# A change to a kernel

A Trainium2 kernel in raw Bass for eight cores. Each change is traced through the code before it is run; then its result is given, and at the end why.

## The inputs

From the reference program:

~~~python
kernel_name = 'mk_prb_d1_jaxref_2048_a8fe0f'
def setup_inputs(seed: int = 0):
    np.random.seed(seed)
    _w = jnp.asarray
    def _L0_attn_setup():
        import jax, jax.numpy as jnp
        import numpy as np
        D_MODEL = 2048
        N_HEADS = 16
        D_K = D_MODEL // N_HEADS
        EPS = 1e-06
        key = jax.random.key(seed)
        ks = jax.random.split(key, 9)
        s = 1.0 / np.sqrt(D_MODEL)
        return {'x': jax.random.normal(ks[0], (4, 4096, D_MODEL), dtype=jnp.float32), 'Wq': jax.random.normal(ks[1], (D_MODEL, D_MODEL), dtype=jnp.float32) * s, 'bq': jnp.zeros((D_MODEL,), dtype=jnp.float32), 'Wk': jax.random.normal(ks[2], (D_MODEL, D_MODEL), dtype=jnp.float32) * s, 'bk': jnp.zeros((D_MODEL,), dtype=jnp.float32), 'Wv': jax.random.normal(ks[3], (D_MODEL, D_MODEL), dtype=jnp.float32) * s, 'bv': jnp.zeros((D_MODEL,), dtype=jnp.float32), 'Wo': jax.random.normal(ks[4], (D_MODEL, D_MODEL), dtype=jnp.float32) * s, 'bo': jnp.zeros((D_MODEL,), dtype=jnp.float32)}
    _L0_attn_in = _L0_attn_setup()
    def _L0_ffn_setup():
        import jax, jax.numpy as jnp
        import numpy as np
        HIDDEN = 2048
        INTER = 5504
        LUT_SIZE = 16
        def _ghost_linear(x, idx, lut):
            w = lut[idx]
            return jnp.einsum('bsh,oh->bso', x, w)
        key = jax.random.key(seed)
        k_x, k_lut, k_g, k_u, k_d = jax.random.split(key, 5)
        x = jax.random.normal(k_x, (2, 4096, HIDDEN), dtype=jnp.float32)
        lut = jax.random.normal(k_lut, (LUT_SIZE,), dtype=jnp.float32) * 0.02
        gate_idx = jax.random.randint(k_g, (INTER, HIDDEN), 0, LUT_SIZE, dtype=jnp.int32)
        up_idx = jax.random.randint(k_u, (INTER, HIDDEN), 0, LUT_SIZE, dtype=jnp.int32)
        down_idx = jax.random.randint(k_d, (HIDDEN, INTER), 0, LUT_SIZE, dtype=jnp.int32)
        return {'x': x, 'lut': lut, 'gate_idx': gate_idx, 'up_idx': up_idx, 'down_idx': down_idx}
    _L0_ffn_in = _L0_ffn_setup()
    _d = {
        "L0_attn_x": _L0_attn_in["x"],
        "L0_attn_Wq": _L0_attn_in["Wq"],
        "L0_attn_bq": _L0_attn_in["bq"],
        "L0_attn_Wk": _L0_attn_in["Wk"],
        "L0_attn_bk": _L0_attn_in["bk"],
        "L0_attn_Wv": _L0_attn_in["Wv"],
        "L0_attn_bv": _L0_attn_in["bv"],
        "L0_attn_Wo": _L0_attn_in["Wo"],
        "L0_attn_bo": _L0_attn_in["bo"],
        "L0_ffn_lut": _L0_ffn_in["lut"],
        "L0_ffn_gate_idx": _L0_ffn_in["gate_idx"],
        "L0_ffn_up_idx": _L0_ffn_in["up_idx"],
        "L0_ffn_down_idx": _L0_ffn_in["down_idx"],
    }
    _x0 = _d["L0_attn_x"]
    _d["L0_attn_x"] = jax.random.normal(jax.random.fold_in(jax.random.key(seed), 1), (2, 4096, 2048), dtype=_x0.dtype)
    del _x0
    return _d
~~~

## The kernel

This version passes the check below. Parts that the changes do not touch are left out, as marked.

~~~python
import contextlib
import numpy as np
import ml_dtypes
import concourse.bass as bass
import concourse.mybir as mybir
from concourse.bass_utils import run_bass_kernel_spmd
F32 = mybir.dt.float32
BF16 = mybir.dt.bfloat16
I8 = mybir.dt.int8
I32 = mybir.dt.int32
U16 = mybir.dt.uint16
U8 = mybir.dt.uint8
AF = mybir.ActivationFunctionType
ALU = mybir.AluOpType
D = 2048
H = 16
S = 4096
T = 1024
NT = 32
OT = 8
DC = 16
IC = 43
NG = 2 * IC
NK = 3 * IC
NU = 4 * NT
NS = 3
WCH = 16
NW3 = 6
LN_EPS = 1e-5
Z_EPS = 1e-6
def unit(u):
    if u < 32:
        return u % 8, u // 8
    return 8 + (u - 32) // 4, (u - 32) % 4
def first_unit(t):
    return t if t < OT else 32 + 4 * (t - OT)
def vec_pairs(k):
    if k < 56:
        return 0 if k % 8 in (0, 3, 6) else 1
    if k < 64:
        return 1
    if k < 96:
        return 2 if k % 4 == 3 else 1
    return 1 if k % 4 == 3 else 2
def act_planes(k):
    return 8 - vec_pairs(k)
def ring_no(k, i):
    return 7 * k + (i - 1, i, i if i < VEC2 else i + 1)[vec_pairs(k)]
def min_needs(k, m):
    return PL0[k] + (m + 2, m + 1, m + 1 if m < VEC2 else m)[vec_pairs(k)]
VEC2 = 2
PL0 = [0]
for _k in range(NK):
    PL0.append(PL0[-1] + act_planes(_k))
PL_ALL = PL0[NK]
def planes_by_unit():
    out, n = [], PL_PRO
    for u in range(NU):
        if u >= 4:
            n += 1 if u < 7 else (4 if u % 5 == 0 else 3)
        out.append(n)
    return out
PL_PRO = 4
KW = 8
PL_A = planes_by_unit()
PL_Q = [PL_A[-1] + 13 * (g + 1) // 8 for g in range(2 * H)]
KS = 0
while PL0[KS + 2] <= PL_Q[-1]:
    KS += 2
PL_G = [PL_Q[-1] + 6 * (ic + 1) + (ic + 1) // 8 for ic in range(IC)]
PL_D = [PL_G[-1] + 40 + 45 * q for q in range(4)]
NCH = WCH + IC
NEV = NCH - 8 - (WCH - 1) + 1
def tile_at(planes):
    return max(k for k in range(NK + 1) if PL0[k] <= planes)
PRE_K = [tile_at(PL_G[-1]) + d for d in (2, 9, 16, 23)]
KA = tile_at(PL_A[NU - 7]) + 2
def gi_sync(k):
    return k < KW + 2 or KA <= k < KS + 2
def gi_count(k):
    return sum(1 for i in range(k % 2, k + 1, 2) if gi_sync(i) == gi_sync(k))
GRP = [(0, 3), (3, 3), (6, 3), (9, 3), (12, 2), (14, 2)]
def build():
    nc = bass.Bass("TRN2", target_bir_lowering=False, dynamic_dma_scratch_size=4096)
    xb = nc.dram_tensor("xb", [S, D], F32, kind="ExternalInput").ap()
    wk = nc.dram_tensor("wk", [4, 128, DC * 512], F32, kind="ExternalInput").ap()
    wv = nc.dram_tensor("wv", [4, 128, DC * 512], F32, kind="ExternalInput").ap()
    wq = nc.dram_tensor("wq", [4, 128, DC * 512], F32, kind="ExternalInput").ap()
    wo = nc.dram_tensor("wo", [4, 128, WCH * 512], F32, kind="ExternalInput").ap()
    bk = nc.dram_tensor("bk", [128, D], F32, kind="ExternalInput").ap()
    bv = nc.dram_tensor("bv", [128, D], F32, kind="ExternalInput").ap()
    bq = nc.dram_tensor("bq", [128, H], F32, kind="ExternalInput").ap()
    bo = nc.dram_tensor("bo", [128, D], F32, kind="ExternalInput").ap()
    gidx = nc.dram_tensor("gidx", [NK, 128, 2 * D], I8, kind="ExternalInput").ap()
    lut16 = nc.dram_tensor("lut16", [1, 16], F32, kind="ExternalInput").ap()
    dkc = nc.dram_tensor("dkc", [128, NT], F32, kind="ExternalInput").ap()
    epc = nc.dram_tensor("epc", [128, OT], F32, kind="ExternalInput").ap()
    eye_in = nc.dram_tensor("eye_in", [128, 128], BF16, kind="ExternalInput").ap()
    y = nc.dram_tensor("y", [T, D], F32, kind="ExternalOutput").ap()
    wh = nc.dram_tensor("wh", [NK, 128, D], BF16, kind="Internal").ap()
    es = contextlib.ExitStack()
    with es:
        def sb(stack, name, shape, dt):
            return stack.enter_context(nc.sbuf_tensor(name, shape, dt))
        def ps(name, shape, dt):
            return es.enter_context(nc.psum_tensor(name, shape, dt))
        def sem(name):
            return es.enter_context(nc.semaphore(name))
        eye_sb = sb(es, "eye_sb", [128, 128], BF16)
# ... lines 110 to 138 left out
        w3r = [sb(es, f"w3r{i}", [128, D], BF16) for i in range(NW3)]
# ... lines 140 to 142 left out
        wdec = [sb(es, f"wdec{i}", [128, D], U16) for i in range(2)]
# ... lines 144 to 152 left out
        ktmp = sb(esA, "ktmp", [128, 512], F32)
# ... lines 154 to 165 left out
        QT = sb(esQ, "QT", [128, H, T], BF16)
        OTs = sb(esQ, "OTs", [128, H, T], BF16)
# ... lines 168 to 170 left out
        aO = sb(esQ, "aO", [128, D], BF16)
# ... lines 172 to 190 left out
        kvb = [ps(f"kvb{i}", [128, 512], F32) for i in range(5)]
        pp = [ps(f"pp{i}", [128, 512], F32) for i in range(2)]
        with nc.psum_tensor("ps_t", [128, 8, 128], BF16) as ps_t:
            pass
        ps_o = ps("ps_o", [128, 512], F32)
        bank = kvb + pp
        qbank = [pp[0], ps_o, pp[1]]
        obank = [pp[1], ps_o]
        kbank = [pp[0], kvb[2], kvb[3]]
        kpair = [pp[0], ps_o]
        ps_u = kvb[4][:].bitcast(BF16).rearrange("p (a b) -> p a b", a=8)
        rbank = [b[:].bitcast(BF16).rearrange("p (a b) -> p a b", a=8) for b in (pp[1], ps_o)]
        dbank = [kvb[4], pp[0], pp[1], ps_o, kvb[0], kvb[1], kvb[2], kvb[3]]
        s_lut = sem("s_lut")
        s_eye = sem("s_eye")
        s_dk = sem("s_dk")
        s_bq = sem("s_bq")
        s_bk0 = sem("s_bk0")
# ... lines 209 to 232 left out
        s_ke = sem("s_ke")
# ... lines 234 to 238 left out
        s_pl = sem("s_pl")
        s_mn = sem("s_mn")
        s_wh = [sem(f"s_wh{i}") for i in range(2)]
        s_kvs = sem("s_kvs")
        s_q = sem("s_q")
        s_qe = sem("s_qe")
        s_z = sem("s_z")
        s_oe = sem("s_oe")
        s_ot = sem("s_ot")
        s_oT = sem("s_oT")
        s_wr = [sem(f"s_wr{i}") for i in range(3)]
        s_g = sem("s_g")
        s_u = sem("s_u")
        s_si = sem("s_si")
        s_h = sem("s_h")
        s_wos = [sem(f"s_wos{i}") for i in range(3)]
        s_w3 = [sem(f"s_w3{i}") for i in range(NW3)]
        s_ch = sem("s_ch")
        s_d = sem("s_d")
# ... lines 258 to 261 left out
        def x_slot(t):
            return t % 4 if t < OT else 0
        def x_round(t):
            return t // 4 + 1 if t < OT else 3 + (t - OT)
        def xn_slot(t):
            return t % 3 if t < OT else 0
        def xT(t, dc):
            if t < OT:
                return xown[:, dc, t * 128 : (t + 1) * 128]
            return xmid[t % 2][:, dc, :]
        def xT_half(t, g):
            return xown[:, g * 8 : (g + 1) * 8, t * 128 : (t + 1) * 128]
        def dec_idx(eng, k):
            if k >= 2:
                eng.wait_ge(s_pl, PL0[k - 1])
                if vec_pairs(k - 2):
                    eng.wait_ge(s_mn, 7 * (k - 2) + (1, 1, VEC2 + 1)[vec_pairs(k - 2)])
            eng.dma_start(out=gi[k % 2][:], in_=gidx[k, :, :]).then_inc((s_gis if gi_sync(k) else s_gi)[k % 2], 16)
        def dec_out(eng, k):
            eng.wait_ge(s_mn, 7 * (k + 1))
            eng.dma_start(out=wh[k, :, :], in_=wdec[k % 2][:].bitcast(BF16)).then_inc((s_whs if k < KS else s_wh)[k % 2], 16)
        def wh_done(eng, k):
            if k < KS:
                eng.wait_ge(s_whs[k % 2], 16 * (k // 2 + 1))
            else:
                eng.wait_ge(s_wh[k % 2], 16 * ((k - KS) // 2 + 1))
        act_at = [0, 0]
        def dec_act(scalar, upto):
            while PL0[act_at[0]] + act_at[1] < min(upto, PL_ALL):
                k, i = act_at
                if i == 0:
                    scalar.wait_ge(s_e, k + 1)
                if i == 0 and vec_pairs(k) == 0:
                    if k >= 2:
                        wh_done(scalar, k - 2)
                    out = wdec[k % 2]
                else:
                    n = ring_no(k, i)
                    if n >= NS:
                        scalar.wait_ge(s_mn, n - NS + 1)
                    out = pln[n % NS]
                p = i if vec_pairs(k) else (i + 7) % 8
                scalar.activation(out[:], gi[k % 2][:].bitcast(BF16), AF.Abs, bias=bi8[:, p : p + 1],
                                  scale=sc8[:, p : p + 1]).then_inc(s_pl, 1)
                act_at[1] += 1
                if act_at[1] == act_planes(k):
                    act_at[0], act_at[1] = k + 1, 0
        def dec_code(vector, k):
            w32 = gi[k % 2][:].bitcast(I32)
            vector.wait_ge((s_gis if gi_sync(k) else s_gi)[k % 2], 16 * gi_count(k))
            vector.tensor_scalar(w32, w32, 0x0E010E01, 0x30003000, ALU.bitwise_and,
                                 ALU.bitwise_or).then_inc(s_e, 1)
        def dec_pair(vector, k, i, w):
            vector.drain()
            vector.tensor_scalar(w[:].bitcast(I32), gi[k % 2][:].bitcast(I32), swi[:, i : i + 1], None,
                                 ALU.bitwise_xor)
            vector.drain()
            vector.tensor_scalar(w[:], w[:], hi[:, i : i + 1], lo[:, i : i + 1], ALU.mult, ALU.max)
        dve_at = [0]
        def dec_dve(vector, upto):
            while dve_at[0] < 7 * NK:
                k, m = divmod(dve_at[0], 7)
                need = min_needs(k, m)
                if need > upto:
                    return
                if m == 4 and k + 1 < NK:
                    dec_code(vector, k + 1)
                if m == 6 and k + 1 < NK and vec_pairs(k + 1):
                    if k >= 1:
                        wh_done(vector, k - 1)
                    dec_pair(vector, k + 1, 7, wdec[(k + 1) % 2])
                if m == VEC2 and vec_pairs(k) == 2:
                    dec_pair(vector, k, 6, pln[(7 * k + m) % NS])
                else:
                    vector.wait_ge(s_pl, need)
                if m > 0 or vec_pairs(k):
                    vector.drain()
                vector.tensor_tensor(wdec[k % 2][:], wdec[k % 2][:], pln[(7 * k + m) % NS][:],
                                     ALU.min).then_inc(s_mn, 1)
                dve_at[0] += 1
        def ln_root(scalar, t):
            scalar.wait_ge(s_var, t + 1)
            scalar.activation(sdev[:], mv[:, 1:2], AF.Sqrt, bias=lneps[:, 0:1]).then_inc(s_sq, 1)
        def ln_stats(vector, t):
            x_t = xts[x_slot(t)]
            vector.wait_ge(s_x[x_slot(t)], 16 * x_round(t))
            for c in range(4):
                vector.bn_stats(st6[:, c, :], x_t[:, c * 512 : (c + 1) * 512])
            vector.drain()
            vector.bn_aggr(mv[:], st6[:])
            vector.drain().then_inc(s_var, 1)
        def ln_scale(vector, t):
            vector.wait_ge(s_sq, t + 1)
            if t >= 2:
                vector.wait_ge(s_xn, 2 * (t - 1))
            r = rstd[:, t % 2 : t % 2 + 1]
            vector.reciprocal(r, sdev[:])
            vector.drain()
            vector.scalar_tensor_tensor(nbias[:, t % 2 : t % 2 + 1], mv[:, 0:1], -1.0, r,
                                        ALU.mult, ALU.mult).then_inc(s_rs, 1)
        def ln_norm_act(scalar, t):
            x_t, xn = xts[x_slot(t)], xns[xn_slot(t)]
            scalar.wait_ge(s_rs, t + 1)
            if t >= 3:
                scalar.wait_ge(s_t, 2 * (t - 2))
            for g in range(2):
                scalar.activation(xn[:, g * 1024 : (g + 1) * 1024],
                                  x_t[:, g * 1024 : (g + 1) * 1024], AF.Identity,
                                  bias=nbias[:, t % 2 : t % 2 + 1],
                                  scale=rstd[:, t % 2 : t % 2 + 1]).then_inc(s_xn, 1)
        def own_evict_a(scalar, t):
            scalar.wait_ge(s_t, 2 * t + 1)
            scalar.copy(xT_half(t, 0), ps_t[:]).then_inc(s_xa, 1)
        def own_evict_b(eng, t):
            eng.wait_ge(s_t, 2 * t + 2)
            if t < 4:
                i = eng.copy(xT_half(t, 1), ps_u)
            else:
                i = eng.tensor_copy(xT_half(t, 1), ps_u)
            i.then_inc(s_xb, 1)
        def own_pe(tensor, t):
            xn = xns[xn_slot(t)]
            for g in range(2):
                tensor.wait_ge(s_xn, 2 * t + g + 1)
                if t:
                    tensor.wait_ge(s_xb if g else s_xa, t)
                for c in range(8):
                    dc = g * 8 + c
                    i = tensor.transpose((ps_u if g else ps_t)[:, c, :],
                                         xn[:, dc * 128 : (dc + 1) * 128], eye_sb[:])
                i.then_inc(s_t, 1)
        def ln_norm(vector, t):
            x_t, xn = xts[x_slot(t)], xns[xn_slot(t)]
            vector.wait_ge(s_sq, t + 1)
            vector.reciprocal(rstd[:, 0:1], sdev[:])
            vector.drain()
            if t > OT:
                vector.wait_ge(s_xe, 16 * (t - OT))
            for g in range(2):
                vector.tensor_scalar(xn[:, g * 1024 : (g + 1) * 1024],
                                     x_t[:, g * 1024 : (g + 1) * 1024],
                                     mv[:, 0:1], rstd[:, 0:1],
                                     ALU.subtract, ALU.mult).then_inc(s_xn, 1)
        def xT_dma(sync, p):
            sync.wait_ge(s_xn, 2 * p + 2)
            if p >= OT + 2:
                sync.wait_ge(s_v, first_unit(p - 1))
            sync.dma_start_transpose(xmid[p % 2][:], xns[xn_slot(p)][:]).then_inc(s_xe, 16)
        def k_mm(tensor, u, nxt=None):
# ... lines 411 to 416 left out
            else:
                tensor.wait_ge(s_ke, u - 1)
            if t >= OT and j == 0:
                tensor.wait_ge(s_xe, 16 * (t - OT + 1))
            if t == 0 and j > 0:
                tensor.wait_ge(s_wk[j], 64)
            kb = kbank[u % 3] if u < 8 else kpair[u % 2]
            for dc in range(DC):
                if u == 0 and dc % 4 == 0:
                    tensor.wait_ge(s_wk0[dc // 4], 16)
                if nxt is not None and dc == 8:
                    own_pe(tensor, nxt)
                i = tensor.matmul(kb[:], xT(t, dc), wk_bf[:, j, dc, :],
                                  start=(dc == 0), stop=(dc == DC - 1))
            i.then_inc(s_k, 1)
        def v_mm(tensor, u, nxt=None):
            t, j = unit(u)
            if t == 0 and j > 0:
                tensor.wait_ge(s_wv[j], 64)
            if u > 0:
                tensor.wait_ge(s_ve, u)
            for dc in range(DC):
                if u == 0 and dc % 4 == 0:
                    tensor.wait_ge(s_wv0[dc // 4], 16)
                if nxt is not None and dc == 4:
                    own_pe(tensor, nxt)
# ... lines 443 to 445 left out
        def k_evict(vector, u):
            t, j = unit(u)
            kb = kbank[u % 3] if u < 8 else kpair[u % 2]
            vector.wait_ge(s_k, u + 1)
            vector.tensor_tensor(ktmp[:], kb[:], bk_bf[:, j * 512 : (j + 1) * 512], ALU.add)
            vector.drain()
            if u >= 2:
                vector.wait_ge(s_kv, u - 1)
            vector.tensor_scalar(kbuf[u % 2][:], ktmp[:], 0.0, dk_sb[:, t : t + 1],
                                 ALU.max, ALU.mult).then_inc(s_ke, 1)
        def v_evict(scalar, u):
            scalar.wait_ge(s_v, u + 1)
            if u >= 2:
                scalar.wait_ge(s_kv, u - 1)
            scalar.copy(vbuf[u % 2][:, :, 0:128],
                        pp[1][:].rearrange("p (a b) -> p a b", a=4)).then_inc(s_ve, 1)
        def kv_mm(tensor, u):
            t, j = unit(u)
# ... lines 464 to 479 left out
        def kv_evict(vector, h):
            vector.scalar_tensor_tensor(
                KV_sb[:, h, 0:128], bv_sb[:, h * 128 : (h + 1) * 128], ksum[:, h : h + 1],
                kvb[h // 3][:, (h % 3) * 129 : (h % 3) * 129 + 128], ALU.mult, ALU.add)
        def kv_evict_last(vector):
            vector.scalar_tensor_tensor(KV_sb[:, 15, 0:125], bv_sb[:, 1920:2045], ksum[:, 15:16],
                                        kvb[0][:, 387:512], ALU.mult, ALU.add)
            vector.scalar_tensor_tensor(KV_sb[:, 15, 125:128], bv_sb[:, 2045:2048], ksum[:, 15:16],
                                        kvb[1][:, 387:390], ALU.mult, ALU.add)
            vector.tensor_copy(KV_sb[:, :, 128], ksum[:])
        def o_mm(tensor, t, g):
            h0, n = GRP[g]
            if g > 1:
                tensor.wait_ge(s_oe, 6 * t + g - 1)
            elif t > 0:
                tensor.wait_ge(s_oT, 2 * t - 1 + g)
            for i in range(n):
                mm = tensor.matmul(obank[g % 2][:, i * 129 : (i + 1) * 129],
                                   QT[:, h0 + i, t * 128 : (t + 1) * 128], KV_sb[:, h0 + i, :],
                                   start=True, stop=True, skip_group_check=True)
            mm.then_inc(s_z, 1)
        def o_norm(vector, t, g):
            h0, n = GRP[g]
            po = obank[g % 2][:, 0 : 129 * n].rearrange("p (a b) -> p a b", a=n)
            vector.wait_ge(s_z, 6 * t + g + 1)
            if t == 0 and g == 0:
                vector.wait_ge(s_ep, 16)
            vector.tensor_scalar(zz[:, 0:n], po[:, :, 128], epc_sb[:, t : t + 1], None, ALU.add)
            vector.drain()
            vector.reciprocal(zz[:, 0:n], zz[:, 0:n])
            vector.drain()
            if g == 0 and t > 0:
                vector.wait_ge(s_ot, 2 * t)
            vector.tensor_tensor(aO[:, h0 * 128 : (h0 + n) * 128].rearrange("p (a b) -> p a b", a=n),
                                 po[:, :, 0:128], zz[:, 0:n].unsqueeze(2).to_broadcast([128, n, 128]),
                                 ALU.mult).then_inc(s_oe, 1)
        def oT_pe(tensor, t, hf):
            tensor.wait_ge(s_oe, 6 * t + 5 + hf)
            for c in range(8):
                h = hf * 8 + c
                i = tensor.transpose(rbank[hf][:, c, :], aO[:, h * 128 : (h + 1) * 128], eye_sb[:])
            i.then_inc(s_ot, 1)
        def oT_evict(vector, t, hf):
            vector.wait_ge(s_ot, 2 * t + hf + 1)
            vector.tensor_copy(OTs[:, hf * 8 : (hf + 1) * 8, t * 128 : (t + 1) * 128],
                               rbank[hf]).then_inc(s_oT, 1)
        def wo_free(n):
            return NEV * (n // 2) + 1 + n % 2
        def w3_wait(eng, n):
            q, ic = divmod(4 * n + 3, IC)
            if ic < IC - 8:
                eng.wait_ge(s_ch, NEV * q + ic + 3)
            else:
                eng.wait_ge(s_d, 8 * (q + 1))
        with nc.Block() as blk:
            @blk.sync
            def _(sync):
                sync.dma_start(out=lut_s[:], in_=lut16).then_inc(s_lut, 16)
                sync.dma_start(out=xts[0][:], in_=xb[0:128, :]).then_inc(s_x[0], 16)
                sync.dma_start(out=eye_sb[:], in_=eye_in).then_inc(s_eye, 16)
                sync.dma_start(out=dk_sb[:], in_=dkc).then_inc(s_dk, 16)
                sync.dma_start(out=xts[1][:], in_=xb[128:256, :]).then_inc(s_x[1], 16)
                for t in (2, 3):
                    sync.dma_start(out=xts[t][:], in_=xb[t * 128 : (t + 1) * 128, :]).then_inc(s_x[t], 16)
                sync.wait_ge(s_wv0[1], 16)
                dec_idx(sync, 0)
                for t in range(4, OT):
                    sync.wait_ge(s_xn, 2 * (t - 3))
                    sync.dma_start(out=xts[t % 4][:],
                                   in_=xb[t * 128 : (t + 1) * 128, :]).then_inc(s_x[t % 4], 16)
                    if t == 5:
                        dec_idx(sync, 1)
                kd = 0
                for u in range(4, NU):
                    p, r = OT + (u - 28) // 4, (u - 28) % 4
                    if u == 12:
                        sync.dma_start(out=bq_sb[:], in_=bq).then_inc(s_bq, 16)
                        sync.dma_start(out=epc_sb[:], in_=epc).then_inc(s_ep, 16)
                        sync.wait_ge(s_xn, 10)
                        sync.dma_start(out=xts[0][:],
                                       in_=xb[OT * 128 : (OT + 1) * 128, :]).then_inc(s_x[0], 16)
                    if u >= 28 and r == 1 and p < NT:
                        xT_dma(sync, p)
                        if p + 1 < NT:
# ... lines 564 to 577 left out
                for k in range(NG):
                    ic, m = divmod(k, 2)
                    wh_done(sync, k)
                    if k == 0:
                        sync.wait_ge(s_kvs, 1)
                    elif k >= 3:
                        p = k - 3
                        if p % 2 == 0:
                            sync.wait_ge(s_g, 2 * (p // 2) + 2)
                        else:
                            sync.wait_ge(s_u, 2 * (p // 2) + 2)
                    sync.dma_start(out=wring[k % 3][:], in_=wh[k, :, :]).then_inc(s_wr[k % 3], 16)
                n3 = 0
                for q in range(4):
                    if q == 0:
                        sync.wait_ge(s_u, NG)
                        sync.wait_ge(s_h, NG)
                    for t in range(8):
                        if q > 0:
                            sync.wait_ge(s_y[t], 16 * q)
                        sync.dma_start(out=xo[t][:],
                                       in_=xb[t * 128 : (t + 1) * 128,
                                              q * 512 : (q + 1) * 512]).then_inc(s_xo[t], 16)
                    last = IC if q == 3 else NW3 + (q * IC + IC - 8 - 4) // 4
                    while n3 < last:
                        if n3 >= NW3:
                            w3_wait(sync, n3 - NW3)
                        k = NG + n3
                        wh_done(sync, k)
                        sync.dma_start(out=w3r[n3 % NW3][:],
                                       in_=wh[k, :, :]).then_inc(s_w3[n3 % NW3], 16)
                        n3 += 1
                    for t in range(8):
                        sync.wait_ge(s_ye, 8 * q + t + 1)
# ... lines 612 to 616 left out
            def _(gpsimd):
# ... lines 618 to 621 left out
                for i in range(2):
                    gpsimd.memset(vbuf[i][:, :, 128:129], 1.0)
                gpsimd.drain().then_inc(s_cst, 1)
                for c in range(4):
                    gpsimd.dma_start(out=wk_bf[:, 0, 4 * c : 4 * c + 4, :],
                                     in_=wk[0, :, c * 2048 : (c + 1) * 2048]).then_inc(s_wk0[c], 16)
                gpsimd.dma_start(out=bk_bf[:, 0:512], in_=bk[:, 0:512]).then_inc(s_bk0, 16)
                for c in range(4):
                    gpsimd.dma_start(out=wv_bf[:, 0, 4 * c : 4 * c + 4, :],
                                     in_=wv[0, :, c * 2048 : (c + 1) * 2048]).then_inc(s_wv0[c], 16)
                for j in range(1, 4):
                    if j == 3:
                        gpsimd.wait_ge(s_xn, 2 * OT)
                    for c in range(4):
                        gpsimd.dma_start(out=wk_bf[:, j, 4 * c : 4 * c + 4, :],
                                         in_=wk[j, :, c * 2048 : (c + 1) * 2048]).then_inc(s_wk[j], 16)
                    if j == 1:
                        gpsimd.dma_start(out=bk_bf[:, 512:2048], in_=bk[:, 512:2048]).then_inc(s_bk, 16)
                    elif j == 3:
                        gpsimd.wait_ge(s_t, 2 * OT)
                    for c in range(4):
                        gpsimd.dma_start(out=wv_bf[:, j, 4 * c : 4 * c + 4, :],
                                         in_=wv[j, :, c * 2048 : (c + 1) * 2048]).then_inc(s_wv[j], 16)
                kd = KW
                for u in range(8, NU):
                    if u >= 124:
                        j = u - 124
                        gpsimd.wait_ge(s_k, u + 1)
                        for c in range(4):
                            gpsimd.dma_start(out=wq_bf[:, j, 4 * c : 4 * c + 4, :],
                                             in_=wq[j, :, c * 2048 : (c + 1) * 2048]).then_inc(s_wq[j], 16)
                    while kd < KS and PL0[kd + 1] <= PL_A[u]:
                        if not gi_sync(kd + 2):
                            dec_idx(gpsimd, kd + 2)
                        kd += 1
                for k in range(KS, NK):
                    if k + 2 < NK:
                        dec_idx(gpsimd, k + 2)
                    dec_out(gpsimd, k)
                    c = k - tile_at(PL_G[36])
                    if 0 <= c < 4:
                        gpsimd.wait_ge(s_oT, 2 * OT)
                        gpsimd.dma_start(out=wos[c // 2][:, c % 2 * 4 : c % 2 * 4 + 4, :],
                                         in_=wo[0, :, c * 2048 : (c + 1) * 2048]).then_inc(s_wos[c // 2], 16)
                    for q in range(4):
                        c = k - PRE_K[q]
                        if q < 3 and 0 <= c < 4:
                            s = 2 * (q + 1) + c // 2
                            if s == 2:
                                gpsimd.wait_ge(s_u, NG)
                            else:
                                gpsimd.wait_ge(s_ch, wo_free(s - 3))
                            gpsimd.dma_start(out=wos[s % 3][:, c % 2 * 4 : c % 2 * 4 + 4, :],
                                             in_=wo[q + 1, :, c * 2048 : (c + 1) * 2048]).then_inc(s_wos[s % 3], 16)
                        if PRE_K[q] <= k < PRE_K[q] + 4:
                            for t in (2 * (k - PRE_K[q]), 2 * (k - PRE_K[q]) + 1):
                                gpsimd.wait_ge(s_xo[t], 16 * (q + 1))
                                gpsimd.dma_start(out=xo[t][:], in_=bo[:, q * 512 : (q + 1) * 512],
                                                 accum_op=ALU.add).then_inc(s_pre[t], 16)
            @blk.scalar
            def _(scalar):
                scalar.wait_ge(s_lut, 16)
                scalar.copy(lut_b[:], lut_s[:]).then_inc(s_lb, 1)
                scalar.wait_ge(s_cst, 1)
                for t in range(2):
                    ln_root(scalar, t)
                    ln_norm_act(scalar, t)
                    own_evict_a(scalar, t)
                    own_evict_b(scalar, t)
                for t in (2, 3):
                    ln_root(scalar, t)
                    ln_norm_act(scalar, t)
                for t in (2, 3):
                    own_evict_a(scalar, t)
                    own_evict_b(scalar, t)
                scalar.wait_ge(s_sc8, 1)
                dec_act(scalar, 2)
                v_evict(scalar, 0)
                dec_act(scalar, 3)
                ln_root(scalar, 4)
                v_evict(scalar, 1)
                ln_norm_act(scalar, 4)
                v_evict(scalar, 2)
                ln_root(scalar, 5)
                own_evict_a(scalar, 4)
                ln_norm_act(scalar, 5)
                v_evict(scalar, 3)
                dec_act(scalar, PL_PRO)
                own_evict_a(scalar, 5)
                for u in range(4, NU):
                    if u in (4, 5):
                        ln_root(scalar, u + 2)
                        ln_norm_act(scalar, u + 2)
                    if u > 28 and u % 4 == 1 and u < NU - 4:
# ... lines 716 to 722 left out
                for ic in range(IC):
                    for h2 in range(2):
                        dec_act(scalar, PL_G[ic] - (4, 2)[h2])
                        scalar.wait_ge(s_g, 2 * ic + h2 + 1)
                        if ic > 0:
                            scalar.wait_ge(s_h, 2 * ic + h2 - 1)
                        scalar.activation(silu[h2][:], bank[(4 * ic + h2) % 6][:],
                                          AF.Silu).then_inc(s_si, 1)
# ... lines 731 to 733 left out
            def _(vector):
# ... lines 735 to 754 left out
                vector.tensor_tensor(swf[:], pr[:, :, 0], pr[:, :, 1], ALU.is_gt)
                vector.drain()
                vector.tensor_copy(swi[:], swf[:])
                vector.drain()
                vector.scalar_tensor_tensor(swt[:], swi[:], 16, swi[:], ALU.logical_shift_left, ALU.bitwise_or)
                vector.drain()
                for i in (6, 7):
                    vector.tensor_scalar(swi[:, i : i + 1], swt[:, i : i + 1],
                                         0x30003000 + i * 0x02000200, None, ALU.bitwise_or)
                vector.drain().then_inc(s_sc8, 1)
                for t in range(4):
                    ln_stats(vector, t)
                    ln_scale(vector, t)
                vector.wait_ge(s_bk0, 16)
                vector.wait_ge(s_dk, 16)
                k_evict(vector, 0)
                vector.drain()
                k_evict(vector, 1)
                dec_code(vector, 0)
                dec_dve(vector, 2)
                ln_stats(vector, 4)
                ln_scale(vector, 4)
                k_evict(vector, 2)
                ln_stats(vector, 5)
                ln_scale(vector, 5)
                k_evict(vector, 3)
                own_evict_b(vector, 4)
                dec_dve(vector, PL_PRO)
                own_evict_b(vector, 5)
                for u in range(4, NU):
                    if u == 8:
# ... lines 786 to 802 left out
                for g in range(2 * H):
# ... lines 804 to 818 left out
                    elif g == 16:
                        kv_evict_last(vector)
                        vector.drain().then_inc(s_kvs, 1)
                    dec_dve(vector, PL_Q[g])
                for ic in range(IC):
                    t, s = divmod(ic - 2, 4)
                    for h2 in range(2):
                        dec_dve(vector, PL_G[ic] - (3, 1)[h2])
                        vector.wait_ge(s_si, 2 * ic + h2 + 1)
                        vector.wait_ge(s_u, 2 * ic + h2 + 1)
                        vector.tensor_tensor(hT[:, ic, h2 * 512 : (h2 + 1) * 512], silu[h2][:],
                                             bank[(4 * ic + 2 + h2) % 6][:], ALU.mult).then_inc(s_h, 1)
                        if 0 <= t < OT:
                            if s < 3:
                                o_norm(vector, t, 2 * s + h2)
                            else:
                                oT_evict(vector, t, h2)
                for q in range(4):
                    dec_dve(vector, PL_D[q] if q < 3 else PL_ALL)
                    for t in range(8):
                        vector.wait_ge(s_d, 8 * q + t + 1)
                        vector.wait_ge(s_pre[t], 16 * (q + 1))
                        vector.tensor_tensor(xo[t][:], dbank[t][:], xo[t][:], ALU.add).then_inc(s_ye, 1)
                        if t % 2:
                            dec_dve(vector, min(PL_D[q] + t, PL_ALL))
            @blk.tensor
            def _(tensor):
                tensor.wait_ge(s_lb, 1)
                tensor.wait_ge(s_cst, 1)
                tensor.matmul(pp[0][:, 0:16], ones_r[:], lut_b[:], start=True, stop=True).then_inc(s_lp, 1)
                tensor.wait_ge(s_eye, 16)
                own_pe(tensor, 0)
# ... lines 851 to 884 left out
                for ic in range(IC):
                    for m in range(2):
                        k = 2 * ic + m
                        tensor.wait_ge(s_wr[k % 3], 16 * (k // 3 + 1))
                        for h2 in range(2):
# ... lines 890 to 892 left out
                            if g >= 6:
                                pic, r = divmod(g - 6, 4)
                                tensor.wait_ge(s_si if r < 2 else s_h, 2 * pic + r % 2 + 1)
                            for dc in range(DC):
                                i = tensor.matmul(bank[g % 6][:], wring[k % 3][:, dc * 128 : (dc + 1) * 128],
                                                  xown[:, dc, h2 * 512 : (h2 + 1) * 512],
                                                  start=(dc == 0), stop=(dc == DC - 1))
                            i.then_inc(s_u if m else s_g, 1)
                            t, s = divmod(ic - 2, 4)
                            if m == 1 and 0 <= t < OT:
                                if s < 3:
                                    o_mm(tensor, t, 2 * s + h2)
                                else:
                                    oT_pe(tensor, t, h2)
                w3_seen = [-1]
                for q in range(4):
                    def mm(t, c):
                        if c < WCH:
                            s = 2 * q + c // 8
                            if c % 8 == 0:
                                tensor.wait_ge(s_wos[s % 3], 32 * (s // 3 + 1))
                            return tensor.matmul(dbank[t][:], OTs[:, c, t * 128 : (t + 1) * 128],
                                                 wos[s % 3][:, c % 8, :], start=(c == 0), stop=False,
                                                 skip_group_check=True)
                        ic = c - WCH
                        n3, r = divmod(q * IC + ic, 4)
                        if n3 > w3_seen[0]:
                            w3_seen[0] = n3
                            tensor.wait_ge(s_w3[n3 % NW3], 16 * (n3 // NW3 + 1))
                        return tensor.matmul(dbank[t][:], hT[:, ic, t * 128 : (t + 1) * 128],
                                             w3r[n3 % NW3][:, r * 512 : (r + 1) * 512],
                                             start=False, stop=(ic == IC - 1), skip_group_check=True)
                    for t in range(8):
                        if q == 0:
                            if t == 0:
                                tensor.wait_ge(s_oT, 2 * OT)
                            if t in (0, 1, 6, 7):
                                tensor.wait_ge(s_h, NG - 3 + (0, 1, 0, 0, 0, 0, 2, 3)[t])
                            elif t in (4, 5):
                                tensor.wait_ge(s_si, NG - 5 + t)
                        else:
                            tensor.wait_ge(s_ye, 8 * (q - 1) + t + 1)
# ... lines 935 to 947 left out
_NC_CACHE = [None]
# ... lines 949 to 951 left out
    def f32(a):
        return np.ascontiguousarray(np.asarray(a, np.float32))
    def colblocks(w):
        wT = f32(np.asarray(w).T)
        return f32(wT.reshape(DC, 128, 4, 512).transpose(2, 1, 0, 3)).reshape(4, 128, DC * 512)
    def rows(b):
        return f32(np.broadcast_to(f32(b).reshape(1, D), (128, D)))
# ... lines 959 to 1000 left out
~~~

## The check

Each version is built for the chip and then run in the instruction-level simulator with its race detector on. The run must end, and the outputs must be finite and agree with the reference within bounds. A version can fail by a data race, a semaphore race, a deadlock, NaN or inf, wrong values, a read of memory that it has not written, or a refusal by the build. The simulator fills memory that was never written with NaN and refuses most reads of bytes that still belong to an earlier tile.

## Change 1, to the kernel above

~~~diff
--- before.py
+++ after.py
@@ -40,7 +40,7 @@
     if k < 64:
         return 1
     if k < 96:
-        return 2 if k % 4 == 3 else 1
+        return 2 if k % 2 else 1
     return 1 if k % 4 == 3 else 2
 def act_planes(k):
     return 8 - vec_pairs(k)
@@ -57,18 +57,18 @@
     out, n = [], PL_PRO
     for u in range(NU):
         if u >= 4:
-            n += 1 if u < 7 else (4 if u % 5 == 0 else 3)
+            n += 1 if u < 7 else (4 if u % 6 == 0 else 3)
         out.append(n)
     return out
-PL_PRO = 4
+PL_PRO = 8
 KW = 8
 PL_A = planes_by_unit()
 PL_Q = [PL_A[-1] + 13 * (g + 1) // 8 for g in range(2 * H)]
 KS = 0
 while PL0[KS + 2] <= PL_Q[-1]:
     KS += 2
-PL_G = [PL_Q[-1] + 6 * (ic + 1) + (ic + 1) // 8 for ic in range(IC)]
-PL_D = [PL_G[-1] + 40 + 45 * q for q in range(4)]
+PL_G = [PL_Q[-1] + 6 * (ic + 1) + (ic + 1) // 6 for ic in range(IC)]
+PL_D = [PL_G[-1] + 39 + 44 * q for q in range(4)]
 NCH = WCH + IC
 NEV = NCH - 8 - (WCH - 1) + 1
 def tile_at(planes):
@@ -199,7 +199,6 @@
         kbank = [pp[0], kvb[2], kvb[3]]
         kpair = [pp[0], ps_o]
         ps_u = kvb[4][:].bitcast(BF16).rearrange("p (a b) -> p a b", a=8)
-        rbank = [b[:].bitcast(BF16).rearrange("p (a b) -> p a b", a=8) for b in (pp[1], ps_o)]
         dbank = [kvb[4], pp[0], pp[1], ps_o, kvb[0], kvb[1], kvb[2], kvb[3]]
         s_lut = sem("s_lut")
         s_eye = sem("s_eye")
@@ -244,7 +243,6 @@
         s_qe = sem("s_qe")
         s_z = sem("s_z")
         s_oe = sem("s_oe")
-        s_ot = sem("s_ot")
         s_oT = sem("s_oT")
         s_wr = [sem(f"s_wr{i}") for i in range(3)]
         s_g = sem("s_g")
@@ -374,7 +372,7 @@
             scalar.copy(xT_half(t, 0), ps_t[:]).then_inc(s_xa, 1)
         def own_evict_b(eng, t):
             eng.wait_ge(s_t, 2 * t + 2)
-            if t < 4:
+            if t < 2:
                 i = eng.copy(xT_half(t, 1), ps_u)
             else:
                 i = eng.tensor_copy(xT_half(t, 1), ps_u)
@@ -422,10 +420,10 @@
                 tensor.wait_ge(s_wk[j], 64)
             kb = kbank[u % 3] if u < 8 else kpair[u % 2]
             for dc in range(DC):
+                if nxt is not None and dc == 8:
+                    own_pe(tensor, nxt)
                 if u == 0 and dc % 4 == 0:
                     tensor.wait_ge(s_wk0[dc // 4], 16)
-                if nxt is not None and dc == 8:
-                    own_pe(tensor, nxt)
                 i = tensor.matmul(kb[:], xT(t, dc), wk_bf[:, j, dc, :],
                                   start=(dc == 0), stop=(dc == DC - 1))
             i.then_inc(s_k, 1)
@@ -489,10 +487,8 @@
             vector.tensor_copy(KV_sb[:, :, 128], ksum[:])
         def o_mm(tensor, t, g):
             h0, n = GRP[g]
-            if g > 1:
+            if 6 * t + g >= 2:
                 tensor.wait_ge(s_oe, 6 * t + g - 1)
-            elif t > 0:
-                tensor.wait_ge(s_oT, 2 * t - 1 + g)
             for i in range(n):
                 mm = tensor.matmul(obank[g % 2][:, i * 129 : (i + 1) * 129],
                                    QT[:, h0 + i, t * 128 : (t + 1) * 128], KV_sb[:, h0 + i, :],
@@ -509,20 +505,13 @@
             vector.reciprocal(zz[:, 0:n], zz[:, 0:n])
             vector.drain()
             if g == 0 and t > 0:
-                vector.wait_ge(s_ot, 2 * t)
+                vector.wait_ge(s_oT, 16 * t)
             vector.tensor_tensor(aO[:, h0 * 128 : (h0 + n) * 128].rearrange("p (a b) -> p a b", a=n),
                                  po[:, :, 0:128], zz[:, 0:n].unsqueeze(2).to_broadcast([128, n, 128]),
                                  ALU.mult).then_inc(s_oe, 1)
-        def oT_pe(tensor, t, hf):
-            tensor.wait_ge(s_oe, 6 * t + 5 + hf)
-            for c in range(8):
-                h = hf * 8 + c
-                i = tensor.transpose(rbank[hf][:, c, :], aO[:, h * 128 : (h + 1) * 128], eye_sb[:])
-            i.then_inc(s_ot, 1)
-        def oT_evict(vector, t, hf):
-            vector.wait_ge(s_ot, 2 * t + hf + 1)
-            vector.tensor_copy(OTs[:, hf * 8 : (hf + 1) * 8, t * 128 : (t + 1) * 128],
-                               rbank[hf]).then_inc(s_oT, 1)
+        def oT_dma(sync, t):
+            sync.wait_ge(s_oe, 6 * (t + 1))
+            sync.dma_start_transpose(OTs[:, :, t * 128 : (t + 1) * 128], aO[:]).then_inc(s_oT, 16)
         def wo_free(n):
             return NEV * (n // 2) + 1 + n % 2
         def w3_wait(eng, n):
@@ -537,17 +526,17 @@
                 sync.dma_start(out=lut_s[:], in_=lut16).then_inc(s_lut, 16)
                 sync.dma_start(out=xts[0][:], in_=xb[0:128, :]).then_inc(s_x[0], 16)
                 sync.dma_start(out=eye_sb[:], in_=eye_in).then_inc(s_eye, 16)
+                dec_idx(sync, 0)
                 sync.dma_start(out=dk_sb[:], in_=dkc).then_inc(s_dk, 16)
                 sync.dma_start(out=xts[1][:], in_=xb[128:256, :]).then_inc(s_x[1], 16)
                 for t in (2, 3):
                     sync.dma_start(out=xts[t][:], in_=xb[t * 128 : (t + 1) * 128, :]).then_inc(s_x[t], 16)
                 sync.wait_ge(s_wv0[1], 16)
-                dec_idx(sync, 0)
                 for t in range(4, OT):
                     sync.wait_ge(s_xn, 2 * (t - 3))
                     sync.dma_start(out=xts[t % 4][:],
                                    in_=xb[t * 128 : (t + 1) * 128, :]).then_inc(s_x[t % 4], 16)
-                    if t == 5:
+                    if t == 4:
                         dec_idx(sync, 1)
                 kd = 0
                 for u in range(4, NU):
@@ -587,6 +576,8 @@
                         else:
                             sync.wait_ge(s_u, 2 * (p // 2) + 2)
                     sync.dma_start(out=wring[k % 3][:], in_=wh[k, :, :]).then_inc(s_wr[k % 3], 16)
+                    if k >= 12 and k % 8 == 4 and (k - 12) // 8 < OT:
+                        oT_dma(sync, (k - 12) // 8)
                 n3 = 0
                 for q in range(4):
                     if q == 0:
@@ -598,7 +589,7 @@
                         sync.dma_start(out=xo[t][:],
                                        in_=xb[t * 128 : (t + 1) * 128,
                                               q * 512 : (q + 1) * 512]).then_inc(s_xo[t], 16)
-                    last = IC if q == 3 else NW3 + (q * IC + IC - 8 - 4) // 4
+                    last = IC - 2 if q == 3 else NW3 + (q * IC + IC - 8 - 4) // 4
                     while n3 < last:
                         if n3 >= NW3:
                             w3_wait(sync, n3 - NW3)
@@ -657,10 +648,11 @@
                 for k in range(KS, NK):
                     if k + 2 < NK:
                         dec_idx(gpsimd, k + 2)
-                    dec_out(gpsimd, k)
+                    if k < NK - 2:
+                        dec_out(gpsimd, k)
                     c = k - tile_at(PL_G[36])
                     if 0 <= c < 4:
-                        gpsimd.wait_ge(s_oT, 2 * OT)
+                        gpsimd.wait_ge(s_oT, 16 * OT)
                         gpsimd.dma_start(out=wos[c // 2][:, c % 2 * 4 : c % 2 * 4 + 4, :],
                                          in_=wo[0, :, c * 2048 : (c + 1) * 2048]).then_inc(s_wos[c // 2], 16)
                     for q in range(4):
@@ -683,24 +675,31 @@
                 scalar.wait_ge(s_lut, 16)
                 scalar.copy(lut_b[:], lut_s[:]).then_inc(s_lb, 1)
                 scalar.wait_ge(s_cst, 1)
-                for t in range(2):
-                    ln_root(scalar, t)
-                    ln_norm_act(scalar, t)
-                    own_evict_a(scalar, t)
-                    own_evict_b(scalar, t)
-                for t in (2, 3):
-                    ln_root(scalar, t)
-                    ln_norm_act(scalar, t)
-                for t in (2, 3):
-                    own_evict_a(scalar, t)
-                    own_evict_b(scalar, t)
+                ln_root(scalar, 0)
+                ln_norm_act(scalar, 0)
+                own_evict_a(scalar, 0)
+                own_evict_b(scalar, 0)
                 scalar.wait_ge(s_sc8, 1)
+                dec_act(scalar, 1)
+                ln_root(scalar, 1)
+                ln_norm_act(scalar, 1)
+                own_evict_a(scalar, 1)
+                own_evict_b(scalar, 1)
+                ln_root(scalar, 2)
+                ln_norm_act(scalar, 2)
                 dec_act(scalar, 2)
+                ln_root(scalar, 3)
+                own_evict_a(scalar, 2)
+                ln_norm_act(scalar, 3)
+                dec_act(scalar, 3)
+                own_evict_a(scalar, 3)
+                dec_act(scalar, 5)
                 v_evict(scalar, 0)
-                dec_act(scalar, 3)
+                dec_act(scalar, 6)
                 ln_root(scalar, 4)
+                ln_norm_act(scalar, 4)
                 v_evict(scalar, 1)
-                ln_norm_act(scalar, 4)
+                dec_act(scalar, 7)
                 v_evict(scalar, 2)
                 ln_root(scalar, 5)
                 own_evict_a(scalar, 4)
@@ -762,16 +761,21 @@
                     vector.tensor_scalar(swi[:, i : i + 1], swt[:, i : i + 1],
                                          0x30003000 + i * 0x02000200, None, ALU.bitwise_or)
                 vector.drain().then_inc(s_sc8, 1)
-                for t in range(4):
+                ln_stats(vector, 0)
+                ln_scale(vector, 0)
+                dec_code(vector, 0)
+                for t in range(1, 4):
                     ln_stats(vector, t)
                     ln_scale(vector, t)
                 vector.wait_ge(s_bk0, 16)
                 vector.wait_ge(s_dk, 16)
                 k_evict(vector, 0)
+                own_evict_b(vector, 2)
+                dec_dve(vector, 2)
                 vector.drain()
                 k_evict(vector, 1)
-                dec_code(vector, 0)
-                dec_dve(vector, 2)
+                own_evict_b(vector, 3)
+                dec_dve(vector, 5)
                 ln_stats(vector, 4)
                 ln_scale(vector, 4)
                 k_evict(vector, 2)
@@ -828,11 +832,8 @@
                         vector.wait_ge(s_u, 2 * ic + h2 + 1)
                         vector.tensor_tensor(hT[:, ic, h2 * 512 : (h2 + 1) * 512], silu[h2][:],
                                              bank[(4 * ic + 2 + h2) % 6][:], ALU.mult).then_inc(s_h, 1)
-                        if 0 <= t < OT:
-                            if s < 3:
-                                o_norm(vector, t, 2 * s + h2)
-                            else:
-                                oT_evict(vector, t, h2)
+                        if 0 <= t < OT and s < 3:
+                            o_norm(vector, t, 2 * s + h2)
                 for q in range(4):
                     dec_dve(vector, PL_D[q] if q < 3 else PL_ALL)
                     for t in range(8):
@@ -899,11 +900,8 @@
                                                   start=(dc == 0), stop=(dc == DC - 1))
                             i.then_inc(s_u if m else s_g, 1)
                             t, s = divmod(ic - 2, 4)
-                            if m == 1 and 0 <= t < OT:
-                                if s < 3:
-                                    o_mm(tensor, t, 2 * s + h2)
-                                else:
-                                    oT_pe(tensor, t, h2)
+                            if m == 1 and 0 <= t < OT and s < 3:
+                                o_mm(tensor, t, 2 * s + h2)
                 w3_seen = [-1]
                 for q in range(4):
                     def mm(t, c):
@@ -916,16 +914,22 @@
                                                  skip_group_check=True)
                         ic = c - WCH
                         n3, r = divmod(q * IC + ic, 4)
+                        k = NG + n3
+                        direct = k >= NK - 2
                         if n3 > w3_seen[0]:
                             w3_seen[0] = n3
-                            tensor.wait_ge(s_w3[n3 % NW3], 16 * (n3 // NW3 + 1))
+                            if direct:
+                                tensor.wait_ge(s_mn, 7 * (k + 1))
+                            else:
+                                tensor.wait_ge(s_w3[n3 % NW3], 16 * (n3 // NW3 + 1))
+                        w3 = wdec[k % 2][:].bitcast(BF16) if direct else w3r[n3 % NW3][:]
                         return tensor.matmul(dbank[t][:], hT[:, ic, t * 128 : (t + 1) * 128],
-                                             w3r[n3 % NW3][:, r * 512 : (r + 1) * 512],
+                                             w3[:, r * 512 : (r + 1) * 512],
                                              start=False, stop=(ic == IC - 1), skip_group_check=True)
                     for t in range(8):
                         if q == 0:
                             if t == 0:
-                                tensor.wait_ge(s_oT, 2 * OT)
+                                tensor.wait_ge(s_oT, 16 * OT)
                             if t in (0, 1, 6, 7):
                                 tensor.wait_ge(s_h, NG - 3 + (0, 1, 0, 0, 0, 0, 2, 3)[t])
                             elif t in (4, 5):
~~~

### Trace

1. The diff, hunk by hunk.
- `vec_pairs`: odd tiles 64..95 become 2. `PL_PRO` 4→8; `u % 5`→`u % 6`; `PL_G` and `PL_D` constants change.
- `rbank` and `s_ot` go, with `oT_pe` and `oT_evict`; `oT_dma` comes on the SP queue, `s_oT` now +16.
- `own_evict_b` moves to VectorE from t=2.
- `k_mm`: `own_pe` is placed before the `s_wk0` wait.
- `o_mm` waits on `s_oe` only; `o_norm` waits `s_oT`.
- Sync: `dec_idx` 0 and 1 earlier, `oT_dma` calls, `last = IC - 2`.
- GpSimd: no `dec_out` for 127 and 128; `s_oT` waits 16*OT.
- ScalarE and VectorE prologues are interleaved anew.
- Tensor: tiles 127 and 128 are read straight from `wdec`.

2. Schedule constants. Old `PL_A[-1]` = 4+3+363+24 = 394; new = 8+3+363+20 = 394. `PL_Q[-1]` = 446 in both. PL0[56]=413, PL0[60]=441, PL0[62]=455, so KS stays 60. `PL_A[121]` is 375 in both, so `KA`, `gi_sync` and `gi_count` keep their values. PL0[64]=469, PL0[96]=469+32*6.5=677, PL_ALL=677+25*6+8*7=883. `PL_G[-1]`=446+258+7=711; tile_at(711)=101 (708), so `PRE_K`=[103,110,117,124]. The last prefetch trip is k=127, below 129, so all eight bias adds still run.

3. Do the new vec-2 tiles break the ring? For such a tile, ScalarE planes take ring entries 7k, 7k+1, 7k+3..7k+6, and VectorE writes 7k+2 by `dec_pair`. Its slot was last read by entry 7k-1, on VectorE itself, and `dec_pair` opens with `vector.drain()`. ScalarE plane i=4 takes 7k+5 and waits `s_mn` 7k+3, which needs only PL0+2 planes. `dec_idx` covers gi reuse with `7*(k-2)+VEC2+1`. This closes by counts.

4. Prologue, ScalarE against VectorE. `dec_act(scalar, 1)` waits `s_sc8` and `s_e`>=1. VectorE runs `dec_code(0)` after `ln_scale(0)`, which needs `s_sq` 1 from `ln_root(0)`, earlier on ScalarE. `ln_root(1)` follows plane 0; no cycle.
`dec_act(5)` writes plane 4 to ring 3 and waits `s_mn`>=1; VectorE gives it in `dec_dve(2)` (need 2), after `k_evict(0)` and `own_evict_b(2)`. `dec_dve(5)` runs m=1..3 with needs 3, 4, 5, all met once `dec_act(5)` has run. Planes 5, 6, 7 wait `s_mn` 2, 3, 4: met. `dec_dve(8)` runs m=4..6, with `dec_code(1)` fed by `dec_idx(sync, 1)` at t==4, and waits `s_pl` 8, supplied after `v_evict(3)`. The old `dec_dve(4)` also waited on that ScalarE call, so no new kind of dependence arises.

5. `own_evict_b(2)` now follows `k_evict(0)`, which needs `s_k`>=1. `own_pe(3)` waits `s_xb`>=3. Could PE do `own_pe(3)` before finishing unit 0? That order is in left-out lines. The printed `k_mm` holds at most one `own_pe` inside unit 0; nxt of 1 or 2 needs only `s_xb`>=1 or 2, both from ScalarE. The old ScalarE stream evicted tile 3 before `v_evict(0)`, so `own_pe(3)` cannot hang on `s_ve`. Not decidable further from print; a small residue remains.
Two engines increment `s_xb`: is it ordered? `own_evict_b(2)` waits `s_t`>=6, whose transposes waited `s_xb`>=2. Yes.

6. LayerNorm buffers. `ln_norm_act(3)` reuses xn slot 0 under `s_t`>=2; `ln_scale` from t=2 waits `s_xn` 2*(t-1) before rewriting `rstd`; `mv` is rewritten only after `ln_scale` saw `s_sq`. `ktmp` between `k_evict(0)` and `k_evict(1)` is still parted by `vector.drain()`. All closed.

7. `oT_dma(t)` waits `s_oe`>=6(t+1), so all 16 heads of `aO` are written. `o_norm(t,0)` waits `s_oT` 16t before overwriting `aO`. DMA t depends on `s_oe` 6(t+1), hence on that same wait, so one transpose is in flight at a time and 16t is unambiguous. The Trainium skill's DMA page asks for a 2-byte dtype, an SBUF destination, 32-byte alignment, the SP or ACT queue and no two transposing streams at once: bf16, OTs, offset t*256 bytes, SP, and the earlier `xT_dma` shares that queue. The destination has steps of 1024 elements between heads, unlike contiguous `xmid`; whether the builder takes it, the Trainium skill does not say.

8. Does the SP queue block itself? Calls are at k=12, 20, ..., 68. At k=12 (t=0) it waits `s_oe` 6, given by VectorE at ic=4, h2=1, which needs `wring` up to k=9 only. At k=68 `s_oe` 48 comes at ic=32, k=65. VectorE then waits `s_oT` 16 at ic=6, needing k=13, issued just after the transpose at k=12. No cycle.

9. `o_mm` banks: index n=6t+g uses `obank[n%2]`; `s_oe`>=n-1 means normalisation n-2 has left that bank. At n=6 it waits 5. The FFN's gate and up matmuls use `bank[0..5]`, without `pp[1]` or `ps_o`. Removed transposes no longer write them, so dropping those waits is consistent.

10. Consumers: GpSimd and PE wait `s_oT` 128, the eight full increments. GpSimd meets this at k=95 (PL_G[36]=674); SP reaches k=68 from tiles long decoded. The xo loads wait `s_u` and `s_h` but not the last transpose; whether xo shares bytes with `aO` is in left-out allocations.

11. Direct tiles: k=127 waits `s_mn` 896 and k=128 waits 903 = 7*129, the exact final count. They use `wdec[1]` and `wdec[0]`; no later tile writes these. `dec_pair(128)` overwrites `wdec[0]` after `wh_done(126)`, still issued. SP stops at n3=40, k=126, so nobody waits for a missing store. PE needs n3=41 and 42 only at ic>=35 of q=3; `.bitcast(BF16)` gives 2048 columns, and r*512 ends at 2048.

12. Tail deadlock? Before q=0, 1 and 2 evictions VectorE decodes to 750, 794 and 838. For 838 it needs code 122, whose gi is issued at GpSimd k=120 after the `s_ch` 75 wait at k=119; PE reaches that in q=2 once q=1 is evicted, which VectorE did first. SP in q=2 stops at k=120 (finished at 833). In q=3, `dec_dve(PL_ALL)` follows every q=2 eviction, so the `s_xo` 64 waits at k=124..127 are met. The progress holds.

13. Weighing: no printed line shows a fault. The riskiest access is the direct PE read of `wdec`, closed by `tensor.wait_ge(s_mn, 7 * (k + 1))`; next the strided transpose into OTs, ordered by `s_oe` and `s_oT`. The hidden transpose order in the prologue and the hidden overlays leave some doubt. The forecast is a pass.

Verdict before the run: it passes the check (chance of passing: 77 in 100).

### Result

The version passed the check. It also gave the right result on a Trainium2 chip.

## Why change 1 passed

A near version failed with a data race:

~~~text
RaceCondition: Single-core race (core 0)
WRITE(ktmp) without proper synchronization with prior op READ(ktmp) which is DVE instruction #46, but this WRITE is only synchronized with DVE instructions through #45.
Prior Instruction I-4198 : DVE TensorScalarPtr out=[dt.bfloat16@kbuf0_set:[[512, 128], [1, 512]]] in=[dt.float32@ktmp_set:[[512, 128], [1, 512]], 0, dt.float32@dk_sb_set:[[32, 128], [1, 1]]] op0=AluOpType.max reverse0=False op1=AluOpType.mult reverse1=False apply_transpose=False is_tensor_scalar_addr=False is_scalar_tensor_tensor=False is_tensor_tensor_scan=False negate_second_output=False  update:S[s_ke]++1
[cut]
~~~

From that version to this one:

~~~diff
--- before.py
+++ after.py
@@ -69,5 +69,5 @@
     KS += 2
 PL_G = [PL_Q[-1] + 6 * (ic + 1) + (ic + 1) // 6 for ic in range(IC)]
-PL_D = [PL_G[-1] + 40 + 45 * q for q in range(4)]
+PL_D = [PL_G[-1] + 39 + 44 * q for q in range(4)]
 NCH = WCH + IC
 NEV = NCH - 8 - (WCH - 1) + 1
@@ -773,4 +773,5 @@
                 own_evict_b(vector, 2)
                 dec_dve(vector, 2)
+                vector.drain()
                 k_evict(vector, 1)
                 own_evict_b(vector, 3)
~~~

`k_evict` stages each unit in the single buffer `ktmp`: one VectorE instruction writes it, and after a `vector.drain()` a second reads it into `kbuf`. The change puts `own_evict_b(vector, 2)` and `dec_dve(vector, 2)` between units 0 and 1. The second unit's write into `ktmp` must still follow the first unit's read.

Nothing inserted supplies that order. `own_evict_b` waits on `s_t`, which TensorE increments. `dec_dve(vector, 2)` runs only k=0, m=0. With `vec_pairs(0)` equal to 0, `if m > 0 or vec_pairs(k)` is false, so it waits on `s_pl` and issues no drain. `k_evict(vector, 1)` waits on `s_k` before its first write and drains only afterwards. The bare `vector.drain()` just before that call is therefore the line that holds.

The near version lacks that line. It also differs in `PL_D`, which the printed code uses only in VectorE's last loop over `q`, after the prologue. Its message names a write of `ktmp` ordered only through DVE instruction #45, against the read at #46, a TensorScalarPtr into `kbuf0` that increments `s_ke`. That reader is the end of `k_evict(vector, 0)`; the unnamed writer is likely the first instruction of `k_evict(vector, 1)`. The rule, that VectorE program order alone does not order this pair, comes from the message. The near version on a chip: not run.

The trace in hindsight. The forecast was right. Step 6 decided it: "`ktmp` between `k_evict(0)` and `k_evict(1)` is still parted by `vector.drain()`". It did not show that the inserted calls give no order of their own, and step 13 ranked the `wdec` read and the strided transpose as riskier. 

Step 5 rested on the unprinted order of `own_pe(3)`, step 7's "unlike contiguous `xmid`" on an unprinted allocation, and step 10 on unprinted overlays. Step 12 uses `s_ch` increments that are not printed. The result settles, for this version, that the build takes the 1024-element step into `OTs` and that the prologue order and overlays caused no failure.

To carry over. When calls are inserted between two uses of one VectorE scratch buffer, check that an explicit drain, or a wait that shows the earlier read complete, still separates that read from the later write; an inserted helper may drain on some trips and not on the one that runs here.
